# Four-deep x1 and x1nT output buffers in the graph stage, with stores tracked by two completion semaphores each instead of a free-slot count

A Trainium2 kernel in raw Bass, reviewed for correctness before it was run.

## The reference

~~~python
import numpy as np
import jax
import jax.numpy as jnp
def _softmax(x, axis=-1):
    return jax.nn.softmax(x, axis=axis)
def _gelu(x):
    return jax.nn.gelu(x, approximate=True)
def _silu(x):
    return jax.nn.silu(x)
def _sigmoid(x):
    return jax.nn.sigmoid(x)
def _layernorm(x, axis=-1, eps=1e-05):
    m = jnp.mean(x, axis=axis, keepdims=True)
    v = jnp.var(x, axis=axis, keepdims=True)
    return (x - m) / jnp.sqrt(v + eps)
def _scatter_add(tgt, idx, src, axis=0):
    return tgt.at[idx].add(src)
def _segment_sum(src, seg, n):
    return jax.ops.segment_sum(src, seg, n)
kernel_name = 'mk_gps_d1_gnn_r8_6fa1f9'
def setup_inputs(seed: int=0):
    np.random.seed(seed)
    _w = jnp.asarray
    def _rec_inputs():
        import jax
        import jax.numpy as jnp
        _gk = jax.random.key(seed)
        x = -0.0002117 + 1 * jax.random.normal(jax.random.fold_in(_gk, 1), (6250, 512), jnp.float32)
        _s = jax.random.randint(jax.random.fold_in(_gk, 2), (50000,), 0, 6250, jnp.int32)
        _d = jax.random.randint(jax.random.fold_in(_gk, 3), (50000,), 0, 6250, jnp.int32)
        _loop = jnp.arange(6250, dtype=jnp.int32)
        src = jnp.concatenate([_s, _d, _loop])
        dst = jnp.concatenate([_d, _s, _loop])
        _o = jnp.argsort(dst, stable=True)
        src = src[_o]
        dst = dst[_o]
        edge_attr_64 = 0.000189758 + 1.00013 * jax.random.normal(jax.random.fold_in(_gk, 12), (106250, 64), jnp.float32)
        return (x, src, dst, edge_attr_64)
    x, src, dst, edge_attr_64 = _rec_inputs()
    def _L0_gnn_setup():
        import jax, jax.numpy as jnp
        import numpy as np
        N_NODES = 6250
        N_EDGES = 100000
        NODE_IN = 512
        EDGE_IN = 64
        HID = 1024
        key = jax.random.key(seed)
        ks = jax.random.split(key, 6)
        x = jax.random.normal(ks[0], (N_NODES, NODE_IN), dtype=jnp.float32)
        edge_index = jax.random.randint(ks[1], (2, N_EDGES), 0, N_NODES, dtype=jnp.int64)
        edge_attr = jax.random.normal(ks[2], (N_EDGES, EDGE_IN), dtype=jnp.float32)
        u = jnp.zeros((1, 16), dtype=jnp.float32)
        batch = jnp.zeros((N_NODES,), dtype=jnp.int64)
        s1 = 1.0 / np.sqrt(NODE_IN + EDGE_IN)
        s2 = 1.0 / np.sqrt(HID)
        W1 = jax.random.normal(ks[3], (NODE_IN + EDGE_IN, HID), dtype=jnp.float32) * s1
        b1 = jnp.zeros((HID,), dtype=jnp.float32)
        W2 = jax.random.normal(ks[4], (HID, NODE_IN), dtype=jnp.float32) * s2
        b2 = jnp.zeros((NODE_IN,), dtype=jnp.float32)
        return {'x': x, 'edge_index': edge_index, 'edge_attr': edge_attr, 'u': u, 'batch': batch, 'W1': W1, 'b1': b1, 'W2': W2, 'b2': b2}
    _L0_gnn_all = _L0_gnn_setup()
    _L0_gnn_in = {k: v for k, v in _L0_gnn_all.items() if k in ('u', 'W1', 'b1', 'W2', 'b2')}
    del _L0_gnn_all
    def _L0_mix_setup():
        import jax, jax.numpy as jnp
        import numpy as np
        key = jax.random.key(seed)
        k1, k2, k3 = jax.random.split(key, 3)
        B, S, E = (4, 512, 512)
        x = jax.random.normal(k1, (B, S, E), dtype=jnp.float32)
        lim_qkv = float(np.sqrt(6.0 / (E + 3 * E)))
        W_qkv = jax.random.uniform(k2, (3 * E, E), minval=-lim_qkv, maxval=lim_qkv, dtype=jnp.float32)
        b_qkv = jnp.zeros((3 * E,), dtype=jnp.float32)
        lim_out = float(np.sqrt(6.0 / (E + E)))
        W_out = jax.random.uniform(k3, (E, E), minval=-lim_out, maxval=lim_out, dtype=jnp.float32)
        b_out = jnp.zeros((E,), dtype=jnp.float32)
        return {'x': x, 'W_qkv': W_qkv, 'b_qkv': b_qkv, 'W_out': W_out, 'b_out': b_out}
    _L0_mix_all = _L0_mix_setup()
    _L0_mix_in = {k: v for k, v in _L0_mix_all.items() if k in ('W_qkv', 'b_qkv', 'W_out', 'b_out')}
    del _L0_mix_all
    def _L0_ffn_setup():
        import jax, jax.numpy as jnp
        import numpy as np
        B, S, D, E, O = (1024, 256, 512, 16, 512)
        key = jax.random.key(seed)
        k_x, k_wg, k_bg, k_we, k_be = jax.random.split(key, 5)
        scale_g = 1.0 / np.sqrt(D)
        scale_e = 1.0 / np.sqrt(D)
        return {'x': jax.random.normal(k_x, (B, S, D), dtype=jnp.float32), 'Wg': jax.random.uniform(k_wg, (D, E), jnp.float32, -scale_g, scale_g), 'bg': jax.random.uniform(k_bg, (E,), jnp.float32, -scale_g, scale_g), 'We': jax.random.uniform(k_we, (E, D, O), jnp.float32, -scale_e, scale_e), 'be': jax.random.uniform(k_be, (E, O), jnp.float32, -scale_e, scale_e)}
    _L0_ffn_all = _L0_ffn_setup()
    _L0_ffn_in = {k: v for k, v in _L0_ffn_all.items() if k in ('Wg', 'bg', 'We', 'be')}
    del _L0_ffn_all
    return {'x': x, 'src': src, 'dst': dst, 'edge_attr_64': edge_attr_64, 'L0_gnn_u': _L0_gnn_in['u'], 'L0_gnn_W1': _L0_gnn_in['W1'], 'L0_gnn_b1': _L0_gnn_in['b1'], 'L0_gnn_W2': _L0_gnn_in['W2'], 'L0_gnn_b2': _L0_gnn_in['b2'], 'L0_mix_W_qkv': _L0_mix_in['W_qkv'], 'L0_mix_b_qkv': _L0_mix_in['b_qkv'], 'L0_mix_W_out': _L0_mix_in['W_out'], 'L0_mix_b_out': _L0_mix_in['b_out'], 'L0_ffn_Wg': _L0_ffn_in['Wg'], 'L0_ffn_bg': _L0_ffn_in['bg'], 'L0_ffn_We': _L0_ffn_in['We'], 'L0_ffn_be': _L0_ffn_in['be']}
def reference(x, src, dst, edge_attr_64, L0_gnn_u, L0_gnn_W1, L0_gnn_b1, L0_gnn_W2, L0_gnn_b2, L0_mix_W_qkv, L0_mix_b_qkv, L0_mix_W_out, L0_mix_b_out, L0_ffn_Wg, L0_ffn_bg, L0_ffn_We, L0_ffn_be):
    import jax
    import jax.numpy as jnp
    def _L0_gnn_ref(x, edge_index, edge_attr, u, batch, W1, b1, W2, b2):
        import jax, jax.numpy as jnp
        import numpy as np
        N_NODES = 6250
        N_EDGES = 100000
        NODE_IN = 512
        EDGE_IN = 64
        HID = 1024
        col = edge_index[1]
        summed = jax.ops.segment_sum(edge_attr, col, num_segments=x.shape[0])
        count = jax.ops.segment_sum(jnp.ones((edge_attr.shape[0],), dtype=x.dtype), col, num_segments=x.shape[0])
        agg = summed / jnp.maximum(count, 1.0)[:, None]
        h = jnp.concatenate([x, agg], axis=-1)
        h = jax.nn.relu(h @ W1 + b1)
        return x + h @ W2 + b2
    def _L0_mix_ref(x, W_qkv, b_qkv, W_out, b_out):
        import jax, jax.numpy as jnp
        import numpy as np
        B, S, E = x.shape
        H = 8
        D = E // H
        qkv = x @ W_qkv.T + b_qkv
        qkv = qkv.reshape(B, S, H, 3 * D)
        q, k, v = jnp.split(qkv, 3, axis=-1)
        q = jax.nn.sigmoid(q)
        k = jax.nn.sigmoid(k)
        i = jnp.sum(q * jnp.sum(k, axis=1, keepdims=True), axis=3, keepdims=True)
        o = jnp.sum(k * jnp.sum(q, axis=1, keepdims=True), axis=3, keepdims=True)
        i_hat = jnp.sum(q * jnp.sum(k / o, axis=1, keepdims=True), axis=3, keepdims=True)
        o_hat = jnp.sum(k * jnp.sum(q / i, axis=1, keepdims=True), axis=3, keepdims=True)
        vw = v * jax.nn.softmax(o_hat, axis=1)
        kv = jnp.einsum('bshd,bshe->bsde', k, vw)
        r = jnp.einsum('bshd,bsde->bshe', q / i, kv) * jax.nn.sigmoid(i_hat)
        values = r.reshape(B, S, E)
        return values @ W_out.T + b_out
    def _L0_ffn_ref(x, Wg, bg, We, be):
        import jax, jax.numpy as jnp
        import numpy as np
        B, S, D, E, O = (1024, 256, 512, 16, 512)
        scores = jax.nn.softmax(jnp.mean(x, axis=1) @ Wg + bg, axis=-1)
        idx = jnp.argmax(scores, axis=-1)
        gate = jnp.take_along_axis(scores, idx[:, None], axis=-1)
        W_sel = We[idx]
        b_sel = be[idx]
        y = jnp.einsum('bsd,bdo->bso', x, W_sel) + b_sel[:, None, :]
        return gate[:, :, None] * y
    edge_index = jnp.stack([src, dst])
    batch0 = jnp.zeros((6250,), jnp.int32)
    xn = _layernorm(x, axis=-1)
    x = x + _L0_gnn_ref(xn, edge_index, edge_attr_64, L0_gnn_u, batch0, L0_gnn_W1, L0_gnn_b1, L0_gnn_W2, L0_gnn_b2) + _L0_mix_ref(xn[None], L0_mix_W_qkv, L0_mix_b_qkv, L0_mix_W_out, L0_mix_b_out)[0]
    x = x + _L0_ffn_ref(_layernorm(x, axis=-1)[None], L0_ffn_Wg, L0_ffn_bg, L0_ffn_We, L0_ffn_be)[0]
    return x
_drawn_inputs = setup_inputs
def setup_inputs(seed=0):
    import zlib
    import numpy as np
    out = dict(_drawn_inputs(seed))
    spreads = {'L0_gnn_u': (0.0, 0.1),
     'L0_gnn_b1': (0.0, 0.1),
     'L0_gnn_b2': (0.0, 0.1),
     'L0_mix_b_qkv': (0.0, 2.0),
     'L0_mix_b_out': (0.0, 0.1)}
    factors = {'L0_mix_W_qkv': 200.0,
     'L0_mix_W_out': 200.0,
     'L0_ffn_Wg': 28.439,
     'L0_ffn_bg': 200.0,
     'L0_ffn_be': 8.0}
    for name, (base, spread) in spreads.items():
        noise = np.random.default_rng([zlib.crc32(name.encode()), seed]).standard_normal(out[name].shape)
        drawn = base * np.exp(spread * noise) if base else spread * noise
        out[name] = jnp.asarray(drawn.astype(out[name].dtype))
    for name, factor in factors.items():
        out[name] = (out[name] * factor).astype(out[name].dtype)
    return out
~~~

## The kernel before

This version passed the check below.

Parts that the change does not touch are left out, as marked.

~~~python
from contextlib import ExitStack
import concourse.bass as bass
from concourse import mybir
ALU = mybir.AluOpType
ACT = mybir.ActivationFunctionType
AX = mybir.AxisListType
F32 = mybir.dt.float32
F32R = mybir.dt.float32r
I32 = mybir.dt.int32
I16 = mybir.dt.int16
P = 128
TOKENS = 6250
DIM = 512
HEADS = 8
HDIM = DIM // HEADS
EDGES = 106250
EDIM = 64
HID = 1024
EXPERTS = 16
CH = DIM // P
QK = 2 * CH
JH = HID // P
BT = 512
FULL = TOKENS // BT
TAIL = TOKENS - FULL * BT
NB = FULL + 1
GT = P // HEADS
EPS = 1e-5
ROWS = 32
NG = FULL * CH + 1
MIX_PARTS = ((0, 8), (8, FULL * CH), (FULL * CH, NG))
TABLES = 5
TROWS = 6400
ECOLS = EDIM + 1
BATCH = 8
SLOTS = 4
LEAD = 3
WHOLE = EDGES // (BATCH * P)
LEFT = [((EDGES - WHOLE * BATCH * P) // P, P), (1, EDGES % P)]
NBATCH = WHOLE + len(LEFT)
# ... lines 41 to 61 left out
EARLY = 1
SHARE_A = [5, 4, 5, 4, 5, 5, 4, 5, 5, 4, 5, 5, 1]
SHARE_B = [1, 1, 1, 0, 1, 1, 1, 0, 1, 1, 1, 0, 0]
SHARE_C = [1, 0, 0, 1, 0, 0, 1, 0, 0, 1, 0, 0, 0]
SHARE_D = [3, 3, 3, 3, 3, 3, 3, 3, 3, 3, 3, 1, 0]
# ... lines 67 to 88 left out
class Edges:
    def __init__(self, ctx, nc, c, p_sum):
        self.c, self.p_sum = c, p_sum
        def sb(what, shape, dt=F32):
            return [ctx.enter_context(nc.sbuf_tensor(f"edge_{what}{k}", shape, dt)) for k in range(SLOTS)]
        def sem(what):
            return ctx.enter_context(nc.semaphore(f"edge_{what}"))
# ... lines 96 to 104 left out
        self.sel = [ctx.enter_context(nc.sbuf_tensor(f"edge_sel{k}", [P, 4, P], F32)) for k in range(2)]
# ... lines 106 to 117 left out
    def load(self, sp, g, k):
# ... lines 119 to 125 left out
        sp.dma_start(self.dst[k][0:rows, 0:m],
                     self.c.dst[bass.ds(at, m * rows)].rearrange("(p m) -> p m", m=m)).then_inc(self.edges_in[k], 16)
        sp.dma_start(self.dst_all[k][0:rows, 0:m * rows],
                     self.c.dst16[bass.ds(at, m * rows)].unsqueeze(0).to_broadcast([rows, m * rows])
# ... lines 130 to 143 left out
    def prepare(self, dve, g, k):
        m, rows = shape_of(g)
        dve.wait_ge(self.edges_in[k], (g - k) * (48 // SLOTS) + 48)
        dve.tensor_scalar(self.dst_f[k][0:rows, 0:m], self.dst[k][0:rows, 0:m], 0.0, None,
                          ALU.add).then_inc(self.dst_step, 1)
        dve.wait_ge(self.dst_step, g + 1)
        dve.tensor_scalar(self.row_a[k][0:rows, 0:m], self.dst_f[k][0:rows, 0:m], self.c.spare[0:rows, :],
# ... lines 151 to 173 left out
    def keep(self, act, g, k, q):
# ... lines 175 to 179 left out
        act.activation(self.sums[k][0:rows, j0:j0 + w, :], self.p_sum[q][0:rows, 0:w * ECOLS]
                       .rearrange("p (w c) -> p w c", w=w), ACT.Copy).then_inc(self.kept, 1)
    def rows(self, dve, g, k, q):
        rows = shape_of(g)[1]
# ... lines 184 to 194 left out
        dve.tensor_scalar(self.row[k][0:rows, cut], self.row_b[k][0:rows, cut], self.c.spare[0:rows, :],
                          0.0, ALU.add, ALU.add).then_inc(self.rows_ready, 1)
    def begin_pool(self, pool):
        pool.sem_inc(self.sums_free, SLOTS - 1)
    def scatter(self, pool, g, k):
        m, rows = shape_of(g)
        for j in range(m):
# ... lines 202 to 208 left out
            pool.indirect_dma_start(
                self.c.table[t], bass.IndirectOffsetOnAxis(ap=self.row[k][0:rows, j:j + 1], axis=0),
                self.sums[k][0:rows, j, :], None, compute_op=ALU.add).then_inc(self.c.scattered[t], 16)
            if j == TABLES - 1:
                pool.sem_inc(self.sums_free, 1)
# ... lines 214 to 219 left out
class Weights:
    def __init__(self, ctx, nc, name, items):
        self.items = items
        self.loaded = [ctx.enter_context(nc.semaphore(f"{name}_loaded{i}")) for i in range(len(items))]
        self.hi_ready = ctx.enter_context(nc.semaphore(f"{name}_hi_ready"))
        self.lo_ready = ctx.enter_context(nc.semaphore(f"{name}_lo_ready"))
# ... lines 226 to 229 left out
    def split_hi(self, act, first=0, last=None):
        for (src, raw, hi, lo), loaded in list(zip(self.items, self.loaded))[first:last]:
            act.wait_ge(loaded, 16)
            act.activation(hi, raw, ACT.Copy).then_inc(self.hi_ready, 1)
    def split_lo(self, dve, first=0, last=None):
        for i, (src, raw, hi, lo) in list(enumerate(self.items))[first:last]:
            dve.wait_ge(self.hi_ready, i + 1)
            dve.tensor_tensor(lo, raw, hi.bitcast(F32), ALU.subtract).then_inc(self.lo_ready, 1)
    def wait(self, pe, count=None):
        pe.wait_ge(self.lo_ready, count or len(self.items))
def products(pe, out, left, right, first=True, last=True):
    n = 3 * len(left)
# ... lines 242 to 247 left out
class Norm:
    def __init__(self, ctx, sem_ctx, nc, c, name, banks):
        def sb(what, shape, dt=F32):
            return ctx.enter_context(nc.sbuf_tensor(f"{name}_{what}", shape, dt))
        self.sems = []
        def sem(what):
            self.sems.append(sem_ctx.enter_context(nc.semaphore(f"{name}_{what}")))
# ... lines 255 to 260 left out
        with nc.sbuf_tensor(f"{name}_early", [P, 2 * CH * BT], F32) as self.early:
# ... lines 262 to 277 left out
    def load(self, sp, b, k, n):
# ... lines 279 to 281 left out
        else:
            sp.dma_start(self.x[k][0:n, 0, :], self.c.x[bass.ds(b * BT, n), :]).then_inc(self.x_in[k], 16)
    def stats(self, dve, b, k, n, s):
        if s == 0:
            dve.wait_ge(self.x_in[k], landed(b, k, 2))
        r = subtiles(n)[s]
        dve.bn_stats(self.raw[0:r, s, :], self.x[k][0:r, s, :]).then_inc(self.raw_ready, 1)
    def aggregate(self, dve, b, k, n):
        dve.wait_ge(self.raw_ready, b * CH + len(subtiles(n)))
# ... lines 291 to 331 left out
    def split_hi(self, act, b, k, n, s):
        act.wait_ge(self.turned, b * CH + (s + 1))
        bank, hi, lo = self.views(k, n, s)
        act.activation(hi, bank, ACT.Copy).then_inc(self.hi_ready, 1)
    def split_lo(self, dve, b, k, n, s):
        dve.wait_ge(self.hi_ready, b * CH + (s + 1))
# ... lines 338 to 354 left out
def constants_stage(nc, c):
    with ExitStack() as ctx:
        sel_f = ctx.enter_context(nc.sbuf_tensor("sel_f", [ROWS, QK, P], F32))
        spare_i = ctx.enter_context(nc.sbuf_tensor("spare_i", [P, 1], I32))
        feat_i = ctx.enter_context(nc.sbuf_tensor("feat_i", [P, CH], I32))
        EACH = EDGES // P
        dst_i = ctx.enter_context(nc.sbuf_tensor("dst_i", [P, EACH + EDGES % P], I32))
        dst_h = ctx.enter_context(nc.sbuf_tensor("dst_h", [P, EACH + EDGES % P], I16))
        expert_i = ctx.enter_context(nc.sbuf_tensor("expert_i", [1, EXPERTS], I32))
        filled, shaped, converted, biases_in = [
            c.front.enter_context(nc.semaphore(name)) for name in ("filled", "shaped", "converted", "biases_in")]
# ... lines 366 to 376 left out
        def _(pool):
# ... lines 378 to 391 left out
            pool.iota(feat_i[:, :], [[P, CH]], base=0, channel_multiplier=1)
            pool.iota(expert_i[:, :], [[1, EXPERTS]], base=0, channel_multiplier=0).then_inc(shaped, 1)
        @block.vector
        def _(dve):
# ... lines 396 to 408 left out
def project_stage(nc, c, edges):
    me = Shared()
    share = Share(EARLY, SHARE_A)
    with ExitStack() as ctx:
        def sb(what, shape, dt=F32):
            return ctx.enter_context(nc.sbuf_tensor(f"pr_{what}", shape, dt))
        def bank(what):
            return ctx.enter_context(nc.psum_tensor(f"pr_{what}", [P, BT], F32))
        def sem(what):
            return c.front.enter_context(nc.semaphore(f"pr_{what}"))
        W3 = 3 * DIM
        RING = 4
        PAIR = 2 * BT
# ... lines 422 to 448 left out
    OUTS = QK + JH
# ... lines 450 to 565 left out
    def dve_program(dve):
# ... lines 567 to 578 left out
        def body(b, k, n, after):
            quads = quad_at(b, k)
            for g, (kind, i) in enumerate(groups(n)):
                for quad in quads.get(g, []):
                    edges.select(dve, *quad)
                if kind == "v":
# ... lines 585 to 588 left out
                    dve.tensor_tensor(v[0:r, i, :], v_bank[i % 2][0:r, :], bias_v[0:r, :],
                                      ALU.add).then_inc(v_bank_free, 1)
                if after and g < len(subtiles(after)):
                    norm.stats(dve, b + 1, 1 - k, after, g)
# ... lines 593 to 602 left out
                if kind == "h" and i == 4:
                    dve.wait_ge(out_free, b * OUTS + (2 + QK))
                    dve.wait_ge(added, b + 1)
                    dve.tensor_tensor(c.sums[:, :], c.sums[:, :], part[k][:, :], ALU.add).then_inc(added, 1)
                for quad in quads.get(g, []):
                    edges.rows(dve, *quad)
# ... lines 609 to 639 left out
def norms_stage(nc, c, edges, before):
# ... lines 641 to 643 left out
    with ExitStack() as ctx:
        def sb(what, shape, dt=F32):
            return ctx.enter_context(nc.sbuf_tensor(f"nm_{what}", shape, dt))
        def bank(what):
            return ctx.enter_context(nc.psum_tensor(f"nm_{what}", [P, BT], F32))
        def sem(what):
            return c.front.enter_context(nc.semaphore(f"nm_{what}"))
        U = 3
        WIDE = 3
# ... lines 653 to 740 left out
    def act_program(act):
        before.over(act)
        def keep_io(b):
            n = sizes[b]
            act.wait_ge(io_mm, b + 1)
            if b >= 2:
                act.wait_ge(turned, b - 1)
            act.activation(io[b % 2][:, 0:n], io_bank[:, 0:n], ACT.Copy).then_inc(io_kept, 1)
        def keep_r(b):
            n = sizes[b]
            act.wait_ge(r_turned, b + 1)
            if b >= 2:
                act.wait_ge(wide_mm, (b - 1) * QK)
            act.activation(r[b % 2][:, 0:n], r_bank[0:ROWS, 0:n], ACT.Copy).then_inc(r_ready, 1)
        keep_io(0)
        keep_io(1)
# ... lines 757 to 767 left out
    def dve_program(dve):
# ... lines 769 to 787 left out
        for b in range(NB):
# ... lines 789 to 803 left out
            dve.wait_ge(added, b + 1)
            dve.tensor_tensor(c.shares[:, :], c.shares[:, :], part[b % 2][:, :], ALU.add).then_inc(added, 1)
    def over(eng):
        eng.wait_ge(added, NB + 1)
    me.sp, me.pe, me.act, me.dve, me.over, me.last = sp_program, pe_program, act_program, dve_program, over, share.last
    return me
def scale_stage(nc, c, edges, before):
# ... lines 811 to 813 left out
    with ExitStack() as ctx:
        def sb(what, shape, dt=F32):
            return ctx.enter_context(nc.sbuf_tensor(f"sc_{what}", shape, dt))
        def bank(what):
            return ctx.enter_context(nc.psum_tensor(f"sc_{what}", [P, BT], F32))
        def sem(what):
            return c.front.enter_context(nc.semaphore(f"sc_{what}"))
        U = 3
        PAIRS = HEADS * HEADS
# ... lines 823 to 887 left out
    def act_program(act):
        before.over(act)
        for b in range(NB):
            n = sizes[b]
            act.wait_ge(io_mm, b + 1)
            if b >= 2:
                act.wait_ge(turned, b - 1)
            act.activation(io[b % 2][:, 0:n], io_bank[b % 2][:, 0:n], ACT.Copy).then_inc(io_kept, 1)
            for quad in share.quads(b):
                edges.keep(act, *quad)
# ... lines 898 to 948 left out
def attend_stage(nc, c, edges, before):
# ... lines 950 to 953 left out
    with ExitStack() as ctx:
        def sb(what, shape, dt=F32):
            return ctx.enter_context(nc.sbuf_tensor(f"at_{what}", shape, dt))
        def bank(what):
            return ctx.enter_context(nc.psum_tensor(f"at_{what}", [P, BT], F32))
        def sem(what):
            return c.front.enter_context(nc.semaphore(f"at_{what}"))
        GROUPS = BT // GT
        STEPS = 4
        HALF = P // 2
# ... lines 964 to 1002 left out
    def sp_program(sp):
# ... lines 1004 to 1052 left out
        for b in range(NB):
# ... lines 1054 to 1075 left out
            if n == BT:
                sp.dma_start(c.base[block_at(b), :].rearrange("(s p) d -> p s d", p=P), done[b % 2][:, :, :]
                             ).then_inc(stored[b % 2], 16)
            else:
                sp.dma_start(c.base[block_at(b), :], done[b % 2][0:n, 0, :]).then_inc(stored[b % 2], 16)
        for k in range(2):
            sp.wait_ge(stored[k], 16 * len(range(k, NB, 2)))
    def pe_program(pe):
        def scores(b, step):
# ... lines 1085 to 1121 left out
        def output(b, i):
# ... lines 1123 to 1126 left out
            products(pe, acc[i % 2][0:r, :],
                     [(r_hi[i % 2][:, ch, 0:r], r_lo[i % 2][:, ch, 0:r]) for ch in range(CH)],
                     [(wo_hi[:, ch, :], wo_lo[:, ch, :]) for ch in range(CH)]).then_inc(acc_mm, 1)
        def sums(quads, at):
            for quad in quads.get(at, []):
# ... lines 1132 to 1162 left out
    def act_program(act):
        def by_token(b, u):
            rows, r = (P, P) if b < FULL else (HDIM, TAIL)
            act.wait_ge(qk_in[b % 2], (b // 2 + 1) * 64 if b < FULL else b // 2 * 64 + 32)
            if b:
                act.wait_ge(scored, b * STEPS - 2 + 2 * u)
# ... lines 1169 to 1171 left out
        def split_r(b, i):
            r = subtiles(sizes[b])[order(sizes[b])[i]]
            act.wait_ge(mixed, b * STEPS + i // 2 * 2 + 2)
            if b * CH + i >= 2:
                act.wait_ge(acc_mm, b * CH + i - 1)
            bank = r_bank[i % 2][:, :].rearrange("p (c t) -> p c t", c=CH)[:, :, 0:r]
            act.activation(r_hi[i % 2][:, :, 0:r], bank, ACT.Copy).then_inc(r_hi_ready, 1)
        def keep(quads, at):
            for quad in quads.get(at, []):
# ... lines 1181 to 1203 left out
    def dve_program(dve):
# ... lines 1205 to 1231 left out
        def residual(b, i):
# ... lines 1233 to 1238 left out
            dve.scalar_tensor_tensor(out=rest[i % 2][0:r, :], in0=x[b % 2][0:r, s, :],
                                     scalar=c.gain[0:r, b * CH + s:b * CH + s + 1], in1=bias[0:r, :],
                                     op0=ALU.mult, op1=ALU.add).then_inc(rest_ready, 1)
        def finish(b, i):
            s = order(sizes[b])[i]
            r = subtiles(sizes[b])[s]
            if i == 0 and b >= 2:
                dve.wait_ge(stored[b % 2], 16 * (b // 2))
            if i == 0 and b == 0:
                for part in mix_stored:
                    dve.wait_ge(part, 16)
            dve.wait_ge(acc_mm, b * CH + (i + 1))
            dve.wait_ge(rest_ready, b * CH + (i + 1))
            dve.scalar_tensor_tensor(out=done[b % 2][0:r, s, :], in0=acc[i % 2][0:r, :],
                                     scalar=c.shift[0:r, b * CH + s:b * CH + s + 1], in1=rest[i % 2][0:r, :],
                                     op0=ALU.add, op1=ALU.add).then_inc(acc_free, 1)
        def select(quads, at):
            for quad in quads.get(at, []):
# ... lines 1257 to 1264 left out
        dve.wait_ge(bias_in, 32)
        dve.tensor_tensor(bias[:, :], bias[:, :], bias_out[:, :], ALU.add).then_inc(bias_ready, 1)
        dve.wait_ge(bias_ready, 1)
        for b in range(NB):
# ... lines 1269 to 1307 left out
def front_stages(nc, c):
    with ExitStack() as ctx:
        edges = Edges(ctx, nc, c, [ctx.enter_context(nc.psum_tensor(f"edge_sum{q}", [P, BT], F32)) for q in range(2)])
        project = project_stage(nc, c, edges)
        def sb(what, shape):
            return ctx.enter_context(nc.sbuf_tensor(what, shape, F32))
# ... lines 1314 to 1317 left out
        with nc.sbuf_tensor("inverse", [P, NG, 2 * HEADS], F32) as c.inverse, \
                nc.sbuf_tensor("kept", [P, CH, TOKENS], F32) as c.kept:
# ... lines 1320 to 1348 left out
def gnn_stage(nc, c):
    with ExitStack() as ctx:
        def sb(what, shape, dt=F32):
            return ctx.enter_context(nc.sbuf_tensor(f"gn_{what}", shape, dt))
        def bank(what):
            return ctx.enter_context(nc.psum_tensor(f"gn_{what}", [P, BT], F32))
        def sem(what):
            return ctx.enter_context(nc.semaphore(f"gn_{what}"))
        AHEAD = 2
        BANKS = 3
        SLOTS_OF = ((0, 1, 2), (3, 4, 5), (6, 7))
        AGGS = 3
        w1_hi = sb("w1_hi", [P, HID], F32R)
        w1_lo = sb("w1_lo", [P, HID], F32R)
        w2_hi = sb("w2_hi", [P, JH, DIM], F32R)
        w2_lo = sb("w2_lo", [P, JH, DIM], F32R)
        b1 = sb("b1", [P, JH])
        agg_raw = sb("agg_raw", [P, TABLES, CH, ECOLS])
        agg_sum = sb("agg_sum", [P, CH, ECOLS])
        agg_mean = sb("agg_mean", [P, CH, 2, EDIM])
        agg_cnt = sb("agg_cnt", [P, CH])
        agg_inv = sb("agg_inv", [P, CH])
        agg = [sb(f"agg{k}", [P, BT], F32R) for k in range(AGGS)]
        pre = [sb(f"pre{k}", [P, JH, BT]) for k in range(2)]
        base = [sb(f"base{k}", [P, CH, DIM]) for k in range(2)]
        hid = [sb(f"hid{k}", [P, BT]) for k in range(2)]
        x1 = [sb(f"x1_{k}", [P, DIM]) for k in range(2)]
        raw1, mv1, std1, rstd1 = sb("raw1", [P, 6]), sb("mv1", [P, 2]), sb("std1", [P, 1]), sb("rstd1", [P, 1])
        x1n = sb("x1n", [P, DIM])
        x1nT = [sb(f"x1nT{k}", [P, CH, P]) for k in range(2)]
        part = [sb(f"part{k}", [P, CH]) for k in range(2)]
        turn_bank = [bank(f"turn{k}") for k in range(2)]
        agg_bank = bank("agg_bank")
        h_bank = [bank(f"h{k}") for k in range(BANKS)]
        acc = [bank(f"acc{k}") for k in range(2)]
        with nc.sbuf_tensor("gn_raw", [P, HID + JH * DIM], F32) as raw:
            pass
        h_hi1, h_lo1, h_hi0, h_lo0 = [sb(what, [P, JH, BT], F32R) for what in ("h_hi1", "h_lo1", "h_hi0", "h_lo0")]
        h_hi, h_lo = [h_hi0, h_hi1], [h_lo0, h_lo1]
        weights = Weights(ctx, nc, "gn_w", [
            (c.w1[DIM:DIM + EDIM, :], raw[at:at + EDIM, 0:HID], w1_hi[at:at + EDIM, :], w1_lo[at:at + EDIM, :])
            for at in (0, EDIM)]
            + [(c.w2[a * P:(a + CH) * P, :].rearrange("(j p) d -> p j d", p=P),
                raw[:, HID + a * DIM:HID + (a + CH) * DIM].rearrange("p (j d) -> p j d", d=DIM),
                w2_hi[:, a:a + CH, :], w2_lo[:, a:a + CH, :]) for a in (0, CH)])
        b1_in = sem("b1_in")
        pre_in, base_in = [sem(f"pre_in{k}") for k in range(2)], [sem(f"base_in{k}") for k in range(2)]
        table_in, agg_step = sem("table_in"), sem("agg_step")
        agg_turned, agg_hi_ready, agg_ready = sem("agg_turned"), sem("agg_hi_ready"), sem("agg_ready")
        h_mm, hid_ready, h_hi_ready, h_ready = sem("h_mm"), sem("hid_ready"), sem("h_hi_ready"), sem("h_ready")
        acc_mm, x1_ready, x1_stored, x1_free = sem("acc_mm"), sem("x1_ready"), sem("x1_stored"), sem("x1_free")
        raw1_ready, mv1_ready, std1_ready, rstd1_ready = sem("raw1_ready"), sem("mv1_ready"), sem("std1_ready"), sem("rstd1_ready")
        x1n_ready, x1n_turned, x1nT_ready = sem("x1n_ready"), sem("x1n_turned"), sem("x1nT_ready")
        x1nT_free, x1nT_stored, parts_added = sem("x1nT_free"), sem("x1nT_stored"), sem("parts_added")
        block = ctx.enter_context(nc.Block())
        @block.sync
        def _(sp):
            def load_pre(b, k, n):
                sp.dma_start(pre[k][:, :, 0:n], c.h_pre[:, cols(b, n)].rearrange("(j p) t -> p j t", p=P)
                             ).then_inc(pre_in[k], 16)
            def load_base(b, k, n):
                if n == BT:
                    sp.dma_start(base[k][:, :, :], c.base[cols(b, n), :].rearrange("(s p) d -> p s d", p=P)
                                 ).then_inc(base_in[k], 16)
                else:
                    sp.dma_start(base[k][0:n, 0, :], c.base[cols(b, n), :]).then_inc(base_in[k], 16)
            def load_tables(b, n):
                for t in range(TABLES):
# ... lines 1417 to 1435 left out
            def body(b, k, n, after):
# ... lines 1437 to 1439 left out
                if later_size(b, 2):
                    sp.wait_ge(hid_ready, b * JH + (JH + AHEAD))
                    load_pre(b + 2, k, later_size(b, 2))
                    sp.wait_ge(x1_ready, b * CH + (CH + AHEAD))
                    load_base(b + 2, k, later_size(b, 2))
            all_blocks(sp, 2, body)
        @block.tensor
        def _(pe):
# ... lines 1448 to 1463 left out
            def hidden(b, k, n, j):
                cut = slice(j * P, (j + 1) * P)
                if j == 0:
                    pe.wait_ge(agg_ready, b + 1)
                pe.wait_ge(hid_ready, b * JH + max(j, AHEAD))
                pe.matmul(h_bank[j % BANKS][:, 0:n], w1_hi[:, cut], agg[b % AGGS][:, 0:n], start=True, stop=False)
                pe.matmul(h_bank[j % BANKS][:, 0:n], w1_lo[:, cut], agg[b % AGGS][:, 0:n], start=False, stop=True
                          ).then_inc(h_mm, 1)
            def output(b, k, n, s):
                r = subtiles(n)[s]
                cut = slice(s * P, s * P + r)
                pe.wait_ge(h_ready, b * JH + (JH + AHEAD))
                pe.wait_ge(x1_ready, b * CH + s + 1)
                products(pe, acc[s % 2][0:r, :], [(h_hi[k][:, j, cut], h_lo[k][:, j, cut]) for j in range(JH)],
                         [(w2_hi[:, j, :], w2_lo[:, j, :]) for j in range(JH)]).then_inc(acc_mm, 1)
            turn_agg(0, BT)
            weights.wait(pe)
# ... lines 1481 to 1500 left out
        def _(act):
            act.sem_inc(x1nT_ready, AHEAD)
            def agg_high(b, k, n):
                act.wait_ge(agg_turned, b + 1)
                if b >= AGGS:
                    act.wait_ge(h_mm, (b - AGGS + 1) * JH)
                act.activation(agg[b % AGGS][:, 0:n], agg_bank[:, 0:n], ACT.Copy).then_inc(agg_hi_ready, 1)
            def deviation1(b, n, s):
                r = subtiles(n)[s]
                act.wait_ge(mv1_ready, b * CH + (s + 1))
                act.activation(std1[0:r, :], mv1[0:r, 1:2], ACT.Sqrt, bias=c.eps[0:r, :]).then_inc(std1_ready, 1)
            def rectify(b, k, n, j):
                act.wait_ge(hid_ready, b * JH + (AHEAD + j + 1))
                if j == 0 and (not isinstance(b, int) or b >= 2):
                    act.wait_ge(acc_mm, b * CH - CH)
                act.activation(h_hi[k][:, j, 0:n], hid[j % 2][:, 0:n], ACT.Relu).then_inc(h_hi_ready, 1)
            def turned(b, n, s):
                r = subtiles(n)[s]
                act.wait_ge(x1n_turned, b * CH + (s + 1))
                act.wait_ge(x1nT_free, b * CH + s + 1)
                act.wait_ge(parts_added, b * CH + s)
                for ch in range(CH):
                    op = act.activation(x1nT[s % 2][:, ch, 0:r], turn_bank[s % 2][:, ch * P:ch * P + r], ACT.Copy,
                                        accum_out=part[s % 2][:, ch:ch + 1])
                op.then_inc(x1nT_ready, 1)
            weights.split_hi(act)
            agg_high(0, 0, BT)
            for j in range(JH):
                rectify(0, 0, BT, j)
            agg_high(1, 1, BT)
            def body(b, k, n, after):
                ns = len(subtiles(n))
                for s in range(CH):
                    if s < ns:
                        deviation1(b, n, s)
# ... lines 1536 to 1548 left out
        def _(dve):
            def add_tables(b, n):
                r, ns = subtiles(n)[-1], len(subtiles(n))
                dve.wait_ge(table_in, b * (16 * TABLES) + 16 * TABLES)
                dve.tensor_reduce(agg_sum[0:r, 0:ns, :], agg_raw[0:r, :, 0:ns, :].rearrange("p t s e -> p s e t"),
                                  AX.X, ALU.add).then_inc(agg_step, 1)
            def divide_sums(b, n):
                r, ns = subtiles(n)[-1], len(subtiles(n))
# ... lines 1557 to 1571 left out
            def add_pre(b, k, n, j):
# ... lines 1573 to 1576 left out
                dve.scalar_tensor_tensor(out=hid[j % 2][:, 0:n], in0=h_bank[j % BANKS][:, 0:n], scalar=b1[:, j:j + 1],
                                         in1=pre[k][:, j, 0:n], op0=ALU.add, op1=ALU.add).then_inc(hid_ready, 1)
            def low(b, k, n, j):
                dve.wait_ge(h_hi_ready, b * JH + j + 1)
                dve.scalar_tensor_tensor(out=h_lo[k][:, j, 0:n], in0=hid[j % 2][:, 0:n], scalar=0.0,
                                         in1=h_hi[k][:, j, 0:n].bitcast(F32), op0=ALU.max, op1=ALU.subtract
                                         ).then_inc(h_ready, 1)
            def first_half(b, k, n, s):
                r = subtiles(n)[s]
                at = b * CH + (s + 1)
                if s == 0:
                    dve.wait_ge(base_in[k], landed(b, k, 2))
                dve.wait_ge(acc_mm, at)
                dve.wait_ge(x1_free, b * CH + s + 1)
                dve.tensor_tensor(x1[s % 2][0:r, :], acc[s % 2][0:r, :], base[k][0:r, s, :], ALU.add
                                  ).then_inc(x1_ready, 1)
                dve.wait_ge(x1_ready, at + AHEAD)
                dve.bn_stats(raw1[0:r, :], x1[s % 2][0:r, :]).then_inc(raw1_ready, 1)
                dve.wait_ge(raw1_ready, at)
                dve.bn_aggr(mv1[0:r, :], raw1[0:r, :]).then_inc(mv1_ready, 1)
            def second_half(b, n, s):
                r = subtiles(n)[s]
                at = b * CH + (s + 1)
                dve.wait_ge(std1_ready, at)
                dve.reciprocal(rstd1[0:r, :], std1[0:r, :]).then_inc(rstd1_ready, 1)
                dve.wait_ge(rstd1_ready, at)
                dve.wait_ge(x1n_turned, b * CH + s)
                dve.tensor_scalar(x1n[0:r, :], x1[s % 2][0:r, :], mv1[0:r, 0:1], rstd1[0:r, :],
                                  ALU.subtract, ALU.mult).then_inc(x1n_ready, 1)
            def add_part(b, s):
                dve.wait_ge(x1nT_ready, b * CH + (s + 1 + AHEAD))
                dve.wait_ge(parts_added, b * CH + (s + 1))
                dve.tensor_tensor(c.token_sum[:, :], c.token_sum[:, :], part[s % 2][:, :], ALU.add
                                  ).then_inc(parts_added, 1)
            dve.sem_inc(x1_ready, AHEAD)
            dve.sem_inc(hid_ready, AHEAD)
            dve.sem_inc(h_ready, AHEAD)
            dve.memset(c.token_sum[:, :], 0.0).then_inc(parts_added, 1)
            add_tables(0, BT)
            divide_sums(0, BT)
# ... lines 1617 to 1624 left out
            def body(b, k, n, after):
                ns = len(subtiles(n))
                ahead = later_size(b, 3)
                for s in range(CH):
# ... lines 1629 to 1644 left out
                    if s == 1 and b:
                        add_part(b - 1, CH - 1)
                    if s == 1 and later_size(b, 2):
                        split_agg(b + 2, k, later_size(b, 2))
                    if 1 <= s < ns:
                        add_part(b, s - 1)
                if ahead:
                    add_tables(b + 3, ahead)
                    divide_sums(b + 3, ahead)
                if not after:
                    add_part(b, ns - 1)
            all_blocks(dve, 2, body)
        @block.gpsimd
        def _(pool):
            pool.sem_inc(x1_free, AHEAD)
            pool.sem_inc(x1nT_free, AHEAD)
            def store_x1(b, n, s):
                r = subtiles(n)[s]
                pool.wait_ge(x1_ready, b * CH + (AHEAD + s + 1))
                pool.dma_start(c.x1[bass.ds(b * BT + s * P, r), :], x1[s % 2][0:r, :]).then_inc(x1_stored, 16)
                pool.wait_ge(x1_stored, b * (16 * CH) + 16 * (s + 1))
                pool.sem_inc(x1_free, 1)
            def store_x1nT(b, n, s):
                r = subtiles(n)[s]
                pool.wait_ge(x1nT_ready, b * CH + (AHEAD + s + 1))
                pool.dma_start(c.x1n[:, bass.ds(b * BT + s * P, r)].rearrange("(c p) t -> p c t", p=P),
                               x1nT[s % 2][:, :, 0:r]).then_inc(x1nT_stored, 16)
                pool.wait_ge(x1nT_stored, b * (16 * CH) + 16 * (s + 1))
                pool.sem_inc(x1nT_free, 1)
            def body(b, k, n, after):
                ns = len(subtiles(n))
                for s in range(ns):
                    store_x1(b, n, s)
                    if s >= 1:
                        store_x1nT(b, n, s - 1)
                store_x1nT(b, n, ns - 1)
            all_blocks(pool, 2, body)
LATE = ("gate_step", "gate_mm", "gate_exp", "gathered", "w_hi_ready", "w_ready", "x_in0", "x_in1", "x_in2",
        "x_in3", "x1_in0", "x1_in1", "x1_in2", "x1_in3", "xT_hi_ready", "xT_ready", "y_mm", "y_ready",
        "y_done", "stored", "done_free")
def expert_stage(nc, c):
    with ExitStack() as ctx:
        def sb(what, shape, dt=F32):
            return ctx.enter_context(nc.sbuf_tensor(f"ex_{what}", shape, dt))
        def bank(what):
            return ctx.enter_context(nc.psum_tensor(f"ex_{what}", [P, BT], F32))
        def sem(what):
            return c.late[what]
        U = 4
        mean = sb("mean", [P, CH])
# ... lines 1695 to 1713 left out
        BANKS = 4
# ... lines 1715 to 1722 left out
        def _(sp):
# ... lines 1724 to 1726 left out
            def load_x1(b, k, n):
# ... lines 1728 to 1730 left out
                else:
                    sp.dma_start(x1[k][0:n, 0, :], c.x1[cols(b, n), :]).then_inc(x1_in[k], 16)
            load_xT(0, 0, BT)
            sp.wait_ge(gathered, 16 * (CH + 1))
# ... lines 1735 to 1738 left out
            def body(b, k, n, after):
                ns = len(subtiles(n))
                if later_size(b, 3):
# ... lines 1742 to 1744 left out
                    load_x1(b + 3, (k + 3) % U, later_size(b, 3))
                sp.wait_ge(stored, b * 16)
                sp.sem_inc(done_free, 1)
                sp.wait_ge(y_done, b * CH + ns)
                sp.sem_inc(c.passed, 1)
                if n == BT:
                    sp.dma_start(c.out[cols(b, n), :].rearrange("(s p) d -> p s d", p=P), done[k % 2][:, :, :]
                                 ).then_inc(stored, 16)
                else:
                    sp.dma_start(c.out[cols(b, n), :], done[k % 2][0:n, 0, :]).then_inc(stored, 16)
            over_blocks(sp, U, body)
            sp.wait_ge(stored, 16 * NB)
        @block.gpsimd
        def _(pool):
# ... lines 1759 to 1767 left out
        def _(pe):
# ... lines 1769 to 1777 left out
            def body(b, k, n, after):
                pe.wait_ge(xT_ready, b + 1)
                for s, r in enumerate(subtiles(n)):
                    cut = slice(s * P, s * P + r)
                    pe.wait_ge(y_ready, b * CH + s + 1)
                    products(pe, y_bank[s % BANKS][0:r, :], [(xT_hi[k][:, ch, cut], xT_lo[k][:, ch, cut]) for ch in range(CH)],
                             [(w_hi[:, ch, :], w_lo[:, ch, :]) for ch in range(CH)]).then_inc(y_mm, 1)
            over_blocks(pe, U, body)
        @block.scalar
        def _(act):
# ... lines 1788 to 1790 left out
            def high(b, k, n):
                act.wait_ge(x_in[k], landed(b, k, U))
                act.activation(xT_hi[k][:, :, 0:n], xT[k][:, :, 0:n], ACT.Copy).then_inc(xT_hi_ready, 1)
            high(0, 0, BT)
            for ch in range(CH):
                act.wait_ge(gathered, 16 * (CH + 1))
                act.activation(w_hi[:, ch, :], w_raw[:, ch, :], ACT.Copy).then_inc(w_hi_ready, 1)
            high(1, 1, BT)
            def ahead(b, k, n, after):
# ... lines 1800 to 1804 left out
        def _(dve):
# ... lines 1806 to 1838 left out
            for ch in range(CH):
                dve.wait_ge(w_hi_ready, ch + 1)
                dve.tensor_tensor(w_lo[:, ch, :], w_raw[:, ch, :], w_hi[:, ch, :].bitcast(F32), ALU.subtract
                                  ).then_inc(w_ready, 1)
            dve.sem_inc(y_ready, BANKS)
            split(1, 1, BT)
            def body(b, k, n, after):
                dve.wait_ge(x1_in[k], landed(b, k, U))
                for s, r in enumerate(subtiles(n)):
                    at = b * CH + (s + 1)
                    dve.wait_ge(y_mm, at)
                    dve.tensor_tensor(y[s % 2][0:r, :], y_bank[s % BANKS][0:r, :], b_raw[0:r, :], ALU.add).then_inc(y_ready, 1)
                    dve.wait_ge(y_ready, at + BANKS)
                    if s == 0:
                        dve.wait_ge(done_free, b)
                    dve.scalar_tensor_tensor(out=done[k % 2][0:r, s, :], in0=y[s % 2][0:r, :], scalar=pick_all[0:r, 1:2],
                                             in1=x1[k][0:r, s, :], op0=ALU.mult, op1=ALU.add).then_inc(y_done, 1)
                    if s == 0 and later_size(b, 2):
                        split(b + 2, (k + 2) % U, later_size(b, 2))
            over_blocks(dve, U, body)
def kernel_body(nc, c):
    with ExitStack() as ctx:
        def sb(what, shape, dt=F32):
            return ctx.enter_context(nc.sbuf_tensor(what, shape, dt))
        c.scattered = [ctx.enter_context(nc.semaphore(f"scattered{t}")) for t in range(TABLES)]
        c.passed = ctx.enter_context(nc.semaphore("passed"))
# ... lines 1865 to 1871 left out
        c.h_pre = nc.dram_tensor("h_pre_T", [HID, TOKENS], F32, kind="Internal").ap()
        c.mix = nc.dram_tensor("mix_rows", [TOKENS, HEADS * HEADS], F32, kind="Internal").ap()
        c.dst16 = nc.dram_tensor("dst16", [EDGES], I16, kind="Internal").ap()
        c.base = nc.dram_tensor("base_rows", [TOKENS, DIM], F32, kind="Internal").ap()
# ... lines 1876 to 1878 left out
        c.gate_in = ctx.enter_context(nc.semaphore("gate_in"))
        with ExitStack() as early, ExitStack() as c.front:
            def sb2(what, shape, dt=F32):
                return early.enter_context(nc.sbuf_tensor(what, shape, dt))
# ... lines 1883 to 1891 left out
        c.late = {name: ctx.enter_context(nc.semaphore(f"ex_{name}")) for name in LATE}
# ... lines 1893 to 1908 left out
def build(nc, shapes):
    c = Shared()
    def given(name):
        shape, dtype = shapes[name]
        return nc.dram_tensor(f"in_{name}", shape, dtype, kind="ExternalInput").ap()
# ... lines 1914 to 1919 left out
    c.out = nc.dram_tensor("out", (TOKENS, DIM), F32, kind="ExternalOutput").ap()
    c.v = nc.dram_tensor("v_rows", [TOKENS, DIM], F32, kind="Internal").ap()
    c.qk = nc.dram_tensor("qk_T", [2 * DIM, TOKENS], F32, kind="Internal").ap()
    c.qk_scaled = nc.dram_tensor("qk_scaled_T", [2 * DIM, TOKENS], F32, kind="Internal").ap()
    c.x1 = nc.dram_tensor("x1_rows", [TOKENS, DIM], F32, kind="Internal").ap()
    c.x1n = nc.dram_tensor("x1n_T", [DIM, TOKENS], F32, kind="Internal").ap()
    c.table = [nc.dram_tensor(f"table{t}", [TROWS, ECOLS], F32, kind="Internal").ap() for t in range(TABLES)]
# ... lines 1927 to 1937 left out
~~~

## The change

The graph stage writes two results per 128-token subtile to DRAM: the residual rows `x1` and the transposed normalised rows `x1nT`. Before, the GpSimd queue waited for each store to land before it issued the next one, and it handed slots back through `x1_free` and `x1nT_free`. Now every subtile of a block has its own slot, and the stores alternate between two semaphores, so two stores of each kind can be in flight. DVE and ScalarE wait directly on the store that last used the slot. The last `x1nT` store of a block moves behind the next block's first `x1` store, so that the queue is not held up at block boundaries.

~~~diff
--- before.py
+++ after.py
@@ -1371,12 +1371,12 @@
         agg = [sb(f"agg{k}", [P, BT], F32R) for k in range(AGGS)]
         pre = [sb(f"pre{k}", [P, JH, BT]) for k in range(2)]
         base = [sb(f"base{k}", [P, CH, DIM]) for k in range(2)]
         hid = [sb(f"hid{k}", [P, BT]) for k in range(2)]
-        x1 = [sb(f"x1_{k}", [P, DIM]) for k in range(2)]
+        x1 = [sb(f"x1_{k}", [P, DIM]) for k in range(CH)]
         raw1, mv1, std1, rstd1 = sb("raw1", [P, 6]), sb("mv1", [P, 2]), sb("std1", [P, 1]), sb("rstd1", [P, 1])
         x1n = sb("x1n", [P, DIM])
-        x1nT = [sb(f"x1nT{k}", [P, CH, P]) for k in range(2)]
+        x1nT = [sb(f"x1nT{k}", [P, CH, P]) for k in range(CH)]
         part = [sb(f"part{k}", [P, CH]) for k in range(2)]
         turn_bank = [bank(f"turn{k}") for k in range(2)]
         agg_bank = bank("agg_bank")
         h_bank = [bank(f"h{k}") for k in range(BANKS)]
@@ -1395,12 +1395,12 @@
         pre_in, base_in = [sem(f"pre_in{k}") for k in range(2)], [sem(f"base_in{k}") for k in range(2)]
         table_in, agg_step = sem("table_in"), sem("agg_step")
         agg_turned, agg_hi_ready, agg_ready = sem("agg_turned"), sem("agg_hi_ready"), sem("agg_ready")
         h_mm, hid_ready, h_hi_ready, h_ready = sem("h_mm"), sem("hid_ready"), sem("h_hi_ready"), sem("h_ready")
-        acc_mm, x1_ready, x1_stored, x1_free = sem("acc_mm"), sem("x1_ready"), sem("x1_stored"), sem("x1_free")
+        acc_mm, x1_ready, x1_stored = sem("acc_mm"), sem("x1_ready"), [sem(f"x1_stored{k}") for k in range(2)]
         raw1_ready, mv1_ready, std1_ready, rstd1_ready = sem("raw1_ready"), sem("mv1_ready"), sem("std1_ready"), sem("rstd1_ready")
         x1n_ready, x1n_turned, x1nT_ready = sem("x1n_ready"), sem("x1n_turned"), sem("x1nT_ready")
-        x1nT_free, x1nT_stored, parts_added = sem("x1nT_free"), sem("x1nT_stored"), sem("parts_added")
+        x1nT_stored, parts_added = [sem(f"x1nT_stored{k}") for k in range(2)], sem("parts_added")
         block = ctx.enter_context(nc.Block())
         @block.sync
         def _(sp):
             def load_pre(b, k, n):
@@ -1516,12 +1516,13 @@
                 act.activation(h_hi[k][:, j, 0:n], hid[j % 2][:, 0:n], ACT.Relu).then_inc(h_hi_ready, 1)
             def turned(b, n, s):
                 r = subtiles(n)[s]
                 act.wait_ge(x1n_turned, b * CH + (s + 1))
-                act.wait_ge(x1nT_free, b * CH + s + 1)
+                if b:
+                    act.wait_ge(x1nT_stored[s % 2], (b - 1) * 32 + (s // 2 + 1) * 16)
                 act.wait_ge(parts_added, b * CH + s)
                 for ch in range(CH):
-                    op = act.activation(x1nT[s % 2][:, ch, 0:r], turn_bank[s % 2][:, ch * P:ch * P + r], ACT.Copy,
+                    op = act.activation(x1nT[s][:, ch, 0:r], turn_bank[s % 2][:, ch * P:ch * P + r], ACT.Copy,
                                         accum_out=part[s % 2][:, ch:ch + 1])
                 op.then_inc(x1nT_ready, 1)
             weights.split_hi(act)
             agg_high(0, 0, BT)
@@ -1586,13 +1587,14 @@
                 at = b * CH + (s + 1)
                 if s == 0:
                     dve.wait_ge(base_in[k], landed(b, k, 2))
                 dve.wait_ge(acc_mm, at)
-                dve.wait_ge(x1_free, b * CH + s + 1)
-                dve.tensor_tensor(x1[s % 2][0:r, :], acc[s % 2][0:r, :], base[k][0:r, s, :], ALU.add
+                if b:
+                    dve.wait_ge(x1_stored[s % 2], (b - 1) * 32 + (s // 2 + 1) * 16)
+                dve.tensor_tensor(x1[s][0:r, :], acc[s % 2][0:r, :], base[k][0:r, s, :], ALU.add
                                   ).then_inc(x1_ready, 1)
                 dve.wait_ge(x1_ready, at + AHEAD)
-                dve.bn_stats(raw1[0:r, :], x1[s % 2][0:r, :]).then_inc(raw1_ready, 1)
+                dve.bn_stats(raw1[0:r, :], x1[s][0:r, :]).then_inc(raw1_ready, 1)
                 dve.wait_ge(raw1_ready, at)
                 dve.bn_aggr(mv1[0:r, :], raw1[0:r, :]).then_inc(mv1_ready, 1)
             def second_half(b, n, s):
                 r = subtiles(n)[s]
@@ -1600,9 +1602,9 @@
                 dve.wait_ge(std1_ready, at)
                 dve.reciprocal(rstd1[0:r, :], std1[0:r, :]).then_inc(rstd1_ready, 1)
                 dve.wait_ge(rstd1_ready, at)
                 dve.wait_ge(x1n_turned, b * CH + s)
-                dve.tensor_scalar(x1n[0:r, :], x1[s % 2][0:r, :], mv1[0:r, 0:1], rstd1[0:r, :],
+                dve.tensor_scalar(x1n[0:r, :], x1[s][0:r, :], mv1[0:r, 0:1], rstd1[0:r, :],
                                   ALU.subtract, ALU.mult).then_inc(x1n_ready, 1)
             def add_part(b, s):
                 dve.wait_ge(x1nT_ready, b * CH + (s + 1 + AHEAD))
                 dve.wait_ge(parts_added, b * CH + (s + 1))
@@ -1655,31 +1657,35 @@
                     add_part(b, ns - 1)
             all_blocks(dve, 2, body)
         @block.gpsimd
         def _(pool):
-            pool.sem_inc(x1_free, AHEAD)
-            pool.sem_inc(x1nT_free, AHEAD)
             def store_x1(b, n, s):
                 r = subtiles(n)[s]
                 pool.wait_ge(x1_ready, b * CH + (AHEAD + s + 1))
-                pool.dma_start(c.x1[bass.ds(b * BT + s * P, r), :], x1[s % 2][0:r, :]).then_inc(x1_stored, 16)
-                pool.wait_ge(x1_stored, b * (16 * CH) + 16 * (s + 1))
-                pool.sem_inc(x1_free, 1)
+                if b or s >= 2:
+                    pool.wait_ge(x1_stored[s % 2], b * 32 + s // 2 * 16)
+                pool.dma_start(c.x1[bass.ds(b * BT + s * P, r), :], x1[s][0:r, :]).then_inc(x1_stored[s % 2], 16)
             def store_x1nT(b, n, s):
                 r = subtiles(n)[s]
                 pool.wait_ge(x1nT_ready, b * CH + (AHEAD + s + 1))
+                if b or s >= 2:
+                    pool.wait_ge(x1nT_stored[s % 2], b * 32 + s // 2 * 16)
                 pool.dma_start(c.x1n[:, bass.ds(b * BT + s * P, r)].rearrange("(c p) t -> p c t", p=P),
-                               x1nT[s % 2][:, :, 0:r]).then_inc(x1nT_stored, 16)
-                pool.wait_ge(x1nT_stored, b * (16 * CH) + 16 * (s + 1))
-                pool.sem_inc(x1nT_free, 1)
+                               x1nT[s][:, :, 0:r]).then_inc(x1nT_stored[s % 2], 16)
             def body(b, k, n, after):
                 ns = len(subtiles(n))
                 for s in range(ns):
                     store_x1(b, n, s)
+                    if s == 0 and b:
+                        store_x1nT(b - 1, BT, CH - 1)
                     if s >= 1:
                         store_x1nT(b, n, s - 1)
-                store_x1nT(b, n, ns - 1)
+                if not after:
+                    store_x1nT(b, n, ns - 1)
             all_blocks(pool, 2, body)
+            for stored in (x1_stored, x1nT_stored):
+                pool.wait_ge(stored[0], FULL * 32 + 16)
+                pool.wait_ge(stored[1], FULL * 32)
 LATE = ("gate_step", "gate_mm", "gate_exp", "gathered", "w_hi_ready", "w_ready", "x_in0", "x_in1", "x_in2",
         "x_in3", "x1_in0", "x1_in1", "x1_in2", "x1_in3", "xT_hi_ready", "xT_ready", "y_mm", "y_ready",
         "y_done", "stored", "done_free")
 def expert_stage(nc, c):
~~~

## The check

The check is the build for the chip, then a run in the instruction-level simulator with its race detector on. The run must end, and the outputs must be finite and agree with the reference within bounds. The ways it can end:

A. it passes
B. a data race: two accesses to the same memory (SBUF, PSUM or DRAM) that nothing orders, a PSUM bank conflict among them
C. a semaphore race: a wait that different increments can meet, or an increment or clear that is not ordered with a wait and can change what the wait sees
D. deadlock or hang: instructions wait on each other for ever, whether the build finds the cycle, the simulator stops, or the run times out
E. NaN or inf turns up in an output or on the way
F. wrong values: finite, but they differ from the reference by more than the check allows
G. a read of memory that was never written or still holds another tile's data, or an access out of bounds
H. the build refuses the kernel: no space, an operand or instruction that the hardware rules do not allow, or a check of the builder such as low-precision accumulation
I. the chip stops the program with an error

## The review, before the run

Blocks run b = 0..12. Blocks 0–11 have four subtiles and block 12 has one (6250 − 6144 = 106 rows). `agg[b % AGGS]` indexes a Python list, so b is a plain integer and `if b:` is decided at build time.

**Store semaphores.** `x1_stored[0]` takes s = 0 and 2, and `x1_stored[1]` takes s = 1 and 3. Before store (b, s), 2b + s//2 stores have gone out on that semaphore. The guard `pool.wait_ge(x1_stored[s % 2], b * 32 + s // 2 * 16)` asks for exactly 16 times that number. One DMA per semaphore is therefore in flight at most, and partial increments of a later store cannot satisfy an earlier wait. The Trainium skill's DMA page names that hazard for DMAs sharing a semaphore. `x1nT_stored` uses the same arithmetic. The delayed store (b−1, 3) waits for (b−1)·32 + 16, which is right. Its place before (b, 0) and (b, 1) keeps the order on each semaphore.

**Reuse of x1[s].** DVE rewrites it one block later, after `dve.wait_ge(x1_stored[s % 2], (b - 1) * 32 + (s // 2 + 1) * 16)`. That is the completion of store (b−1, s). Examples: (1,0) waits for 16, (1,3) for 32, and (12,0) for 368 of 400. The other readers, `bn_stats` and the `tensor_scalar` into `x1n`, run on DVE itself, whose own waits on `raw1_ready` and `x1n_turned` cover them, and the reuse distance has grown from two subtiles to four.

**Reuse of x1nT[s].** The ScalarE wait has the same form on `x1nT_stored`. The only other reader is the store. `part[s % 2]` stays guarded by `parts_added`. `turn_bank[s % 2]` is still read two deep, and its producer side is not in the diff.

**Block 0.** It has no reuse wait and needs none, since four subtiles meet four fresh slots. The removed `sem_inc` seeds have no remaining visible waiter.

**Deadlock.** The Pool order is x1(b,0), x1nT(b−1,3), x1(b,1), x1nT(b,0), and so on.
- x1(b,0) needs stores from block b−1, all issued earlier. DVE's earlier `add_part` waits also need ScalarE's `turned` for block b−1.
- Those in turn need x1nT stores of block b−2. The last of them, (b−2,3), is issued near the start of Pool's block b−1.
- `turned(b,3)` needs store (b−1,3), issued right after x1(b,0).

No wait points at a later Pool instruction.

**Tail and end.** Block 12 issues x1(12,0), then x1nT(11,3), then x1nT(12,0) under `if not after`. Every subtile is stored once. The totals are 12·32 + 16 = 400 and 12·32 = 384, which match the closing waits `FULL * 32 + 16` and `FULL * 32`. All DRAM writes land before Pool leaves the block, so the expert stage reads finished rows.

**Other hazards.** `acc` still frees through `x1_ready`, and `base` reloads still wait on `x1_ready`. Shapes, dtypes, DRAM slices and arithmetic are unchanged apart from the slot index. The number of semaphores is unchanged: four out, four in.

**SBUF.** This is the place that deserves the least trust, because the allocations outside the stage are not all shown. The addition is 2·2048 + 2·2048 = 8192 bytes per partition. The stage's main parts in bytes are:
- weights 40960, and table tiles with `agg` about 14.5K;
- `pre` 32768, `base` 16384, `hid` 4096;
- `x1` 8192, `x1n` 2048, `x1nT` 8192;
- the four h tiles 65536.

The sum is about 192.7K bytes. `gn_raw` shares the h space. The skill's SBUF page gives about 208 KiB usable (212,992 bytes), which leaves roughly 20K for the persistent constants. Those visible here are small, and the `early` and `front` tensors appear to be closed before this stage.

Chances: A 91%, B 2%, C 1.5%, D 1.5%, E 0.3%, F 0.7%, G 0.5%, H 2%, I 0.5%.

Forecast: A.

## The result

The version passed the check. It also gave the right result on a Trainium2 chip.

## Why

The change replaces an issue-and-wait store loop with stores that stay in flight. It holds because every reuse and every semaphore stage is still tied to a landed DMA.

**One DMA per semaphore.** `x1_stored[0]` counts subtiles 0 and 2, and `x1_stored[1]` counts 1 and 3. Before a store, Pool waits with `pool.wait_ge(x1_stored[s % 2], b * 32 + s // 2 * 16)`. For (5, 2) this is 176, and eleven earlier stores have gone out on that semaphore: two in each of blocks 0–4, plus (5, 0). The previous store on a semaphore has therefore landed before the next starts.

Without that guard, two stores could add to one counter together. DVE's wait for the first could then be met by a mixture of increments from both. The Trainium skill's page "DMA: Bandwidth & Descriptors" warns of exactly this. Not run.

**Slot reuse.** DVE rewrites `x1[s]` after `dve.wait_ge(x1_stored[s % 2], (b - 1) * 32 + (s // 2 + 1) * 16)`, the count reached when (b−1, s) has landed. ScalarE does the same for `x1nT[s]`. The wait looks one whole block back, so it fits only because both lists were widened to `range(CH)` and every access became `[s]`.

Had the write kept `[s % 2]`, subtile 2 would have overwritten slot 0 while subtile 0's store might still be reading it, and no wait shown would cover that. Had only a read kept it, subtiles 2 and 3 would have been read from the wrong slot. Neither was run.

**The delayed store.** In code order on Pool, x1(b, 0) comes first, then `store_x1nT(b - 1, BT, CH - 1)`, then x1(b, 1). ScalarE's `turned(b, 3)` waits for `x1nT_stored[1]` to reach 32·b, which that delayed store supplies. The store before it, x1(b, 0), needs `first_half(b, 0)`, whose visible waits do not ask for x1nT(b−1, 3). No cycle forms.

The delayed call passes block b−1 and size `BT`. Only blocks 0–11 are ever delayed, so the size is right. On its semaphore it comes after (b−1, 1) and before (b, 1), which matches its guard value (b−1)·32 + 16.

**Last block.** Block 12 has one subtile, so semaphore 0 ends at 12·32 + 16 = 400 and semaphore 1 at 384. The closing waits are `FULL * 32 + 16` and `FULL * 32`. Asking 400 of both would have hung Pool. That was not run.

**What stayed two deep.** `acc`, `turn_bank` and `part` keep `s % 2`. The semaphores shown for `acc` and `part`, `x1_ready` and `parts_added`, keep their counts and seeds. Removing `x1_free` and `x1nT_free` takes no ordering away from these buffers in the code shown.

**Space.** Four more 2048-byte tiles add 8192 bytes per partition. The build accepted them.

The passing check settles that the run ended, that the race detector found nothing, and that the outputs agree with the reference within the check's bounds. It does not show which single wait is indispensable, since no run left one out. It also does not say whether the change made the kernel faster. The turn and table programs partly lie in left-out lines, and for those the pass is the only evidence.

## On a chip

A simulator pass leaves open how far the in-flight stores overlap on the chip, because DMA completion times can differ there. Here a Trainium2 run also gave the right result, and the ordering of the stores rests on waits for full completion counts. One correct run does not cover every possible timing.

## The review in hindsight

The forecast of A was right. The deciding step was counting the stores per semaphore: "Before store (b, s), 2b + s//2 stores have gone out on that semaphore. The guard … asks for exactly 16 times that number." That closed both the semaphore race and the slot reuse, because the DVE and ScalarE waits then name a landed store.

The second useful step was placing the delayed store in Pool's order and checking that "No wait points at a later Pool instruction." The third was the tail sum, 400 and 384 against the closing waits, which handles the block with one subtile.

SBUF was named as the place of least trust, with a total of about 192.7K bytes. That was a fair doubt, given allocations outside the stage, and the build settled it.

## What to carry to other kernels

When an issue-and-wait DMA loop is turned into one with stores in flight, count for each semaphore how many stores precede each wait, and check that at most one is in flight on it, unless the wait takes the total of all those in flight. Check that the distance the reuse wait looks back equals the number of slots, and that every access to the buffer changed its index with it. Work out the last, shorter block separately, and make sure a closing wait covers the stores that no later trip waits for.
